# A change to a kernel

A Trainium2 kernel in raw Bass. Each change is traced through the code before it is run; then its result is given, and at the end why.

## The inputs

From the reference program:

~~~python
kernel_name = 'mk_gnn_resnorm_d2_gnn_r32_d3fb3a'
~~~

The reference program's inputs, by name, type and shape:

~~~text
x: float32 [3125, 128]
src: int32 [103125]
dst: int32 [103125]
edge_attr_64: float32 [103125, 64]
edge_weight: float32 [103125]
L1_gnn_W_node: float32 [128, 128]
L1_gnn_W_edge: float32 [128, 64]
L1_gnn_a: float32 [4, 96]
~~~

## The kernel

This version passes the check below. Parts that the changes do not touch are left out, as marked.

~~~python
from contextlib import ExitStack
import numpy as np
import concourse.bass as bass
from concourse import mybir
F32, BF16, I32 = mybir.dt.float32, mybir.dt.bfloat16, mybir.dt.int32
ALU, ACT = mybir.AluOpType, mybir.ActivationFunctionType
AX = mybir.AxisListType
P = 128
N, D, E, DE = 3125, 128, 103125, 64
H, HD = 4, 32
NB = -(-N // P)
NL = N - (NB - 1) * P
NP = NB * P
NT = -(-E // P)
EL = E - (NT - 1) * P
TR = 7
RW = TR * P
RF, RL = divmod(E, RW)
RR = RF + 1
TP = RR * TR
BT = 2 * NB + 1
BTP = BT + 1
HT = BTP // 2
SLOTS = P * NB * BT
REC = 8
SG = 62
SH = SG // 2
NG = NT // SG
assert NG * SG == NT and RR <= P and BT == 51 and HT == 26
LAYERS = 3
GW = D + 2 * H
TBL = NP + 2 * P
EPS = 1e-5
MW = D + H + 1
BANK = 512
BPB = BANK // P
RING = 5
NQ = BTP // BPB
TI = -(-HT // BPB)
HR, MR = 3, 4
assert NB % RING == 0 and NB % 6 == 1
def banks_of(n):
    return [list(range(s, min(s + BPB, n))) for s in range(0, n, BPB)]
def before(n, ring):
    if n >= ring:
        return NQ + n - ring + 1
    return max(m for m in range(NQ) if m % ring == n) + 1
def build(nc, x, src, dst, edge_attr, edge_weight, w_node, w_edge, att, out):
    ctx = ExitStack()
    slots = nc.dram_tensor("slots", (SLOTS + P, REC), F32, kind="Internal").ap()
    g_x = [nc.dram_tensor(f"g_x{l}", (TBL, D), F32, kind="Internal").ap() for l in range(LAYERS + 1)]
    g_h = nc.dram_tensor("g_h", (TBL, GW), F32, kind="Internal").ap()
    g_max = nc.dram_tensor("g_max", (TBL, H), F32, kind="Internal").ap()
    g_sum = nc.dram_tensor("g_sum", (TBL, MW), F32, kind="Internal").ap()
    turned = nc.dram_tensor("turned", (NB, P, BTP, 2, P), BF16, kind="Internal").ap()
    adj = nc.dram_tensor("adj", (NB, P, NP), F32, kind="Internal").ap()
    with ctx:
        def sb(name, shape, dt, c=ctx):
            return c.enter_context(nc.sbuf_tensor(name, shape, dt))
        def sem(name):
            return ctx.enter_context(nc.semaphore(name))
        ident = sb("ident", [P, P], F32)
# ... lines 63 to 67 left out
        cur = sb("cur", [P, NB, D], F32)
        acc = sb("acc", [P, NB, D], F32)
# ... lines 70 to 81 left out
        xs = sb("xs", [P, NB, D], F32, early)
# ... lines 83 to 102 left out
            ea = sb("ea", [P, 2, SH, 2, DE], F32, c)
            eaT = sb("eaT", [P, 2, BANK], F32, c)
        with ExitStack() as c:
            r3 = sb("r3", [P, 2, HT, REC], F32, c)
            oh_d, oh_s = sb("oh_d", [P, 2, P, HT], BF16, c), sb("oh_s", [P, 2, P, HT], BF16, c)
            oh_w = sb("oh_w", [P, 2, 3, P, HT], BF16, c)
            loc = sb("loc", [P, 2, 2, HT], BF16, c)
            wsp = sb("wsp", [P, 2, 3, HT], BF16, c)
            wres = sb("wres", [P, 2, 2, HT], F32, c)
            arow = sb("arow", [P, NP], F32, c)
            tb = sb("tb", [P, 2, HT, 2, P], BF16, c)
        with ExitStack() as c:
            ablk = sb("ablk", [P, RING, NP], F32, c)
            stage = sb("stage", [P, RING, D], F32, c)
            curT = sb("curT", [P, NP], F32, c)
        early.close()
        with ExitStack() as c:
            hsp = sb("hsp", [P, NB, 3, D + 2 * H], BF16, c)
            r6 = sb("r6", [P, 3, BTP, REC], F32, c)
# ... lines 122 to 151 left out
            g_tmp = sb("g_tmp", [P, H, P], F32, c)
            g_a, g_b = sb("g_a", [P, GW], F32, c), sb("g_b", [P, GW], F32, c)
            g_old, g_msg, g_new = sb("g_old", [P, GW], F32, c), sb("g_msg", [P, GW], F32, c), sb("g_new", [P, GW], F32, c)
            g_s = sb("g_s", [P, 4, H], F32, c)
            g_m, g_e = sb("g_m", [P, NB, H], F32, c), sb("g_e", [P, NB, H], F32, c)
        g_num = ablk[:, 0:2, :].rearrange("p r n -> p (r n)")[:, 0:NB * MW].rearrange("p (b n) -> p b n", b=NB)
        hx = ablk[:, 0:2, :].rearrange("p r n -> p (r n)")[:, 0:NB * (D + 2 * H)].rearrange("p (b n) -> p b n", b=NB)
        HG, MG = (0, 1, 3), (7, 4)
        CUTS, DCUTS = (2, 4, 6), (2, 4, 6)
        bank = [ctx.enter_context(nc.psum_tensor(f"bank{i}", [P, BANK], F32)) for i in range(8)]
        names = """consts clears ld_idx ld_w ld_x zeroed ea0 ea1 first_ready base_ready ahead_bc
            ahead_ready base_ps wt_ps wt_sb eaT_ps eaT_sb se_ps se_free rec_se place_ready place_ps place_sb
            place_free rec_ready staged armed half0 half1 landed need_ready block_in upto_sb upto_ps edge_done
            r3a r3b r3_free0 r3_free1 oh_ready oh_used0 oh_used1 row_ps row_free row_sb diag_ps row_add adj_out
            a0 a1 a2 a3 a4 a_used0 a_used1 a_used2 a_used3 a_used4 stage_sb stage_free lay_ps lay_sb lay_T cur_sb
            x1_ready x1T_ps x1T_sb h_ps h_sb h_split
            r6_in0 r6_in1 r6_in2 rT_in0 rT_in1 rT_in2 r6_free d6_ready dlr_ready d16_ready turn_ps turn_sb turn_out0 turn_out1 at_ps at_sb atT_ps z_sb zT_ps zs_sb v_ps m_sb emn_sb mg_ps arg_sb ex_sb
            flag_ready bad_sb bad_ps key_bc2 g_init g_ld g_zeroed g_x0 g_keys g_bc g_in0 g_in1 g_in2 g_in3 g_in4 g_armed g_msgs g_arg g_ex g_tot g_news g_out
            g_done g_back g_backed g_hx g_hr g_fin g_emn
            hg_ps msg_sb msg_used num_free y_sb outs rs_var rs_std""".split()
        s = {n: sem(n) for n in names}
        e_rows = lambda t: t[0:RF * RW].rearrange("(r w) -> r w", w=RW)
        e_rest = lambda t: t[RF * RW:E].rearrange("(r w) -> r w", r=1)
        ANY_LAYERS = [("spmm", g_x[l], g_x[l + 1], 2) for l in range(LAYERS)]
        ANY_ATT = [("max", g_h, g_max, 3), ("sum", g_h, g_sum, 3)]
# ... lines 177 to 179 left out
        def _(sp):
# ... lines 181 to 184 left out
            for h in range(H):
                sp.dma_start(acat[h * HD:(h + 1) * HD, :, h], att[h, :].rearrange("(k d) -> d k", k=3),
                             allow_slow_non_contiguous=True).then_inc(s["ld_w"], 16)
            sp.dma_start(wn[:, :], w_node).then_inc(s["ld_w"], 16)
            for k in range(2):
                sp.dma_start(we2[:, k, :], w_edge).then_inc(s["ld_w"], 16)
            def load_attr(g, buf, tiles=SH, last=0):
                view = edge_attr[bass.ds(g * (SG * P), SG * P), :] if not last else None
                if view is not None:
# ... lines 194 to 196 left out
                else:
# ... lines 198 to 204 left out
                    e0 += (SH - 1) * P
                    sp.dma_start(ea[0:EL, buf, SH - 1, 1, :], edge_attr[e0:E, :]).then_inc(s[f"ea{buf}"], 16)
            load_attr(0, 0)
            load_attr(1, 1)
# ... lines 209 to 211 left out
            sp.dma_start(xs[:, 0:NB - 1, :], x[0:(NB - 1) * P, :].rearrange("(b p) d -> p b d", p=P))\
                .then_inc(s["ld_x"], 16)
            sp.dma_start(xs[0:NL, NB - 1, :], x[(NB - 1) * P:N, :]).then_inc(s["ld_x"], 16)
            sp.dma_start(slots[0:SLOTS, :].rearrange("(p j t) f -> p j (t f)", p=P, j=NB),
                         zrec[:, :].rearrange("p (o n) -> p o n", o=1).broadcast_to([P, NB, BT * REC]))\
                .then_inc(s["zeroed"], 16)
            sp.dma_start(slots[SLOTS:SLOTS + P, :], zrec[:, 0:REC]).then_inc(s["zeroed"], 16)
            with sp.Fori(1, NG // 2) as g2:
                for buf in range(2):
                    sp.wait_ge(s["eaT_ps"], (g2 * 2 + (buf - 1)) * -(-SH // BPB))
                    load_attr(g2 * 2 + buf, buf)
            sp.wait_ge(s["eaT_ps"], (NG - 2) * -(-SH // BPB))
            load_attr(NG - 1, 0, last=1)
            all_slots = slots[0:SLOTS, :].rearrange("(p t) f -> p (t f)", p=P)
            def fast_layers():
                sp.wait_ge(s["need_ready"], 1)
                sp.wait_ge(s["edge_done"], 2)
                with sp.Fori(0, NB) as j:
                    sp.wait_ge(s["landed"], sp.value_load(need[0:1, bass.ds(j, 1)], min_val=1, max_val=2 * NG))
                    sp.sem_inc(s["block_in"], 1)
                    for c in range(2):
                        sp.wait_ge(s[f"r3_free{c}"], j + 1)
                        n = HT if c == 0 else HT - 1
                        sp.dma_start(r3[:, c, 0:n, :].rearrange("p t f -> p (t f)"),
                                     all_slots[:, bass.ds(j * (BT * REC) + c * HT * REC, n * REC)])\
                            .then_inc(s["r3a" if c == 0 else "r3b"], 16)
                for n in ("adj_out", "turn_out0", "turn_out1"):
                    sp.wait_ge(s[n], 16 * NB)
                with sp.Fori(0, LAYERS * NB // RING) as r:
                    for u in range(RING):
                        sp.wait_ge(s[f"a_used{u}"], r + 1)
                        sp.dma_start(ablk[:, u, :], adj[bass.ds((r % (NB // RING)) * RING + u, 1), :, :]
                                     .rearrange("o p n -> (o p) n")).then_inc(s[f"a{u}"], 16)
            def any_layers():
                sp.wait_ge(s["g_init"], 5)
                for a, t in ((g_src, src), (g_dst, dst)):
                    sp.dma_start(a[:, 0:NT - 1], t[0:(NT - 1) * P].rearrange("(t p) -> p t", p=P),
                                 allow_slow_non_contiguous=True).then_inc(s["g_ld"], 16)
                    sp.dma_start(a[0:EL, NT - 1:NT], t[(NT - 1) * P:E].rearrange("(p o) -> p o", o=1))\
                        .then_inc(s["g_ld"], 16)
                for t in g_x + [g_h, g_max, g_sum]:
                    w = t.shape[1]
                    sp.dma_start(t.rearrange("(p r) w -> p r w", p=P), g_zero[:, 0:w].rearrange("p (o w) -> p o w", o=1)
                                 .broadcast_to([P, TBL // P, w])).then_inc(s["g_zeroed"], 16)
                sp.wait_ge(s["g_zeroed"], 16 * (LAYERS + 4))
                sp.wait_ge(s["ld_x"], 64)
                sp.dma_start(g_x[0][0:NP, :].rearrange("(b p) d -> p b d", p=P), xs[:, :, :]).then_inc(s["g_x0"], 16)
                sp.wait_ge(s["g_done"], LAYERS * NT + 1)
                for l in range(LAYERS):
                    sp.dma_start(ablk[:, l, :].rearrange("p (b d) -> p b d", b=NB),
                                 g_x[l + 1][0:NP, :].rearrange("(b p) d -> p b d", p=P)).then_inc(s["g_back"], 16)
            def any_attention():
                sp.wait_ge(s["g_hx"], 1)
                sp.dma_start(g_h[0:NP, :].rearrange("(b p) d -> p b d", p=P), hx).then_inc(s["g_hr"], 16)
                sp.wait_ge(s["g_done"], len(passes) * NT + 1)
                sp.wait_ge(s["g_hr"], 16)
                sp.dma_start(g_num, g_sum[0:NP, :].rearrange("(b p) d -> p b d", p=P)).then_inc(s["g_fin"], 16)
                sp.dma_start(g_m[:, :, :], g_max[0:NP, :].rearrange("(b p) d -> p b d", p=P)).then_inc(s["g_fin"], 16)
            def fast_attention():
                sp.wait_ge(s["h_split"], 1)
                def load(j, n, b, turns=True):
                    sp.wait_ge(s["r6_free"], n + 1)
                    sp.dma_start(r6[:, b, 0:BT, :].rearrange("p t f -> p (t f)"),
                                 all_slots[:, bass.ds(j * (BT * REC), BT * REC)]).then_inc(s[f"r6_in{b}"], 16)
                    if turns:
                        sp.wait_ge(s["hg_ps"], (n + 1) * NQ)
                        for c in range(2):
                            sp.dma_start(rT[:, b, c * HT:(c + 1) * HT, :, :].rearrange("p t k n -> p (t k n)"),
                                         turned[bass.ds(j, 1), :, c * HT:(c + 1) * HT, :, :]
                                         .rearrange("o p t k n -> (o p) (t k n)")).then_inc(s[f"rT_in{b}"], 16)
# ... lines 282 to 302 left out
        def _(pool):
            pool.memset(src_i[:, :], -1).then_inc(s["clears"], 1)
            pool.memset(dst_i[:, :], NP - 1).then_inc(s["clears"], 1)
            pool.memset(acat[:, :, :], 0.0).then_inc(s["clears"], 1)
            pool.memset(zrec[:, :], 0.0).then_inc(s["clears"], 1)
            c = s["consts"]
            pool.memset(w_r[:, :], 0.0).then_inc(c, 1)
            pool.memset(ident[:, :], 0.0).then_inc(c, 1)
            pool.memset(identb[:, :], 0.0).then_inc(c, 1)
            pool.memset(ones[:, :], 1.0).then_inc(c, 1)
            pool.memset(upper[:, :], 1.0).then_inc(c, 1)
            pool.memset(xs[:, NB - 1, :], 0.0).then_inc(c, 1)
            pool.memset(trash[:, 1:2], 1.0).then_inc(c, 1)
            pool.memset(zerob[:, :], 0.0).then_inc(c, 1)
# ... lines 317 to 325 left out
                               pattern=[[0, 1]], channel_multiplier=-1).then_inc(c, 1)
            pool.iota(trash[:, 0:1], pattern=[[0, 1]], base=SLOTS, channel_multiplier=1,
                      allow_small_or_imprecise_dtypes=True).then_inc(c, 1)
            pool.iota(iota_n[:, :], pattern=[[1, P]], base=1, channel_multiplier=0,
                      allow_small_or_imprecise_dtypes=True).then_inc(c, 1)
            pool.iota(iota_nt[:, :, :], pattern=[[1, P], [0, BTP]], base=1, channel_multiplier=0,
                      allow_small_or_imprecise_dtypes=True).then_inc(c, 1)
            pool.wait_ge(s["zeroed"], 32)
            pool.wait_ge(s["rec_ready"], 1)
            def scatter(g, k):
                pool.tensor_copy(st_rec[:, k, :, :], rec[:, bass.ds(g * SG + k * SH, SH), :]).then_inc(s["staged"], 1)
                pool.tensor_copy(st_slot[:, k, :], slot_i[:, bass.ds(g * SG + k * SH, SH)]).then_inc(s["staged"], 1)
                pool.wait_ge(s["staged"], g * 4 + (2 * k + 2))
                pool.sem_inc(s["armed"], 1)
                for u in range(SH):
                    pool.indirect_dma_start(
                        out=slots, out_offset=bass.IndirectOffsetOnAxis(ap=st_slot[:, k, u:u + 1], axis=0),
                        in_=st_rec[:, k, u, :], in_offset=None).then_inc(s[f"half{k}"], 16)
            def fast_scatter():
                pool.wait_ge(s["rec_se"], 2)
                for k in range(2):
                    scatter(0, k)
                with pool.Fori(1, NG) as g:
                    pool.wait_ge(s["rec_se"], g + 2)
                    for k in range(2):
                        pool.wait_ge(s[f"half{k}"], g * (16 * SH))
                        pool.sem_inc(s["landed"], 1)
                        scatter(g, k)
                for k in range(2):
                    pool.wait_ge(s[f"half{k}"], NG * 16 * SH)
                    pool.sem_inc(s["landed"], 1)
            def any_tiles(k):
                kind, table, result, gathers = passes[k]
                n0 = k * NT
                with pool.Fori(0, NT) as t:
                    pool.wait_ge(s["g_keys"], t + (n0 + 1))
                    pool.sem_inc(s["g_armed"], 1)
                    def gather(rows, t_, col, w):
                        pool.indirect_dma_start(out=rows[:, 0:w], out_offset=None, in_=t_,
                                                in_offset=bass.IndirectOffsetOnAxis(ap=g_ki[:, col:col + 1], axis=0))\
                            .then_inc(s[f"g_in{k}"], 16)
                    gather(g_a, table, 0, table.shape[1])
                    if kind == "max":
                        gather(g_b, g_h, 1, GW)
                    elif kind == "sum":
                        gather(g_b, g_max, 1, H)
                    gather(g_old, result, 1, result.shape[1])
                    pool.wait_ge(s["g_news"], t + (n0 + 1))
                    pool.sem_inc(s["g_armed"], 1)
                    pool.indirect_dma_start(out=result, out_offset=bass.IndirectOffsetOnAxis(ap=g_so[:, 0:1], axis=0),
                                            in_=g_new[:, 0:result.shape[1]], in_offset=None).then_inc(s["g_out"], 16)
                    pool.wait_ge(s["g_out"], t * 16 + (n0 + 1) * 16)
                    pool.sem_inc(s["g_done"], 1)
            def any_layers():
                pool.wait_ge(s["edge_done"], 2)
                pool.memset(g_src[:, :], NP).then_inc(s["g_init"], 1)
                pool.memset(g_dst[:, :], NP).then_inc(s["g_init"], 1)
                pool.memset(g_zero[:, :], 0.0).then_inc(s["g_init"], 1)
                pool.memset(g_low[:, :], 1.0).then_inc(s["g_init"], 1)
                pool.iota(g_trash[:, :], pattern=[[0, 1]], base=NP + P, channel_multiplier=1,
                          allow_small_or_imprecise_dtypes=True).then_inc(s["g_init"], 1)
                pool.wait_ge(s["g_init"], 5)
                pool.affine_select(out=g_low[:, :], in_=g_low[:, :], compare_op=ALU.is_ge, fill=0.0, base=-1,
# ... lines 389 to 393 left out
            def any_attention():
                pool.wait_ge(s["g_hr"], 16)
                for k in range(LAYERS, len(passes)):
                    any_tiles(k)
# ... lines 398 to 405 left out
        def _(pe):
# ... lines 407 to 421 left out
            NC = len(chunks)
# ... lines 423 to 443 left out
            pe.wait_ge(s["bad_sb"], 1)
            pe.matmul(bank[3][:, 0:P], ones[:, :], diag[:, :], start=True, stop=True).then_inc(s["key_bc2"], 1)
            pe.wait_ge(s["bad_sb"], 2)
            pe.matmul(bank[4][:, 0:1], ones[:, :], bad[:, 3:4], start=True, stop=True).then_inc(s["bad_ps"], 1)
            pe.wait_ge(s["place_ready"], 1)
            for n in range(4 * TR):
# ... lines 450 to 452 left out
                a = (rank, w_r, src1, dst1)[f]
                pe.transpose(bank[n % 2][:, 0:P], a[:, b * P:(b + 1) * P], ident[:, :]).then_inc(s["place_ps"], 1)
            pe.wait_ge(s["upto_sb"], 1)
            pe.matmul(bank[2][:, 0:NB], ones[:, :], upto[:, :], start=True, stop=True).then_inc(s["upto_ps"], 1)
            with pe.Fori(1, NG // 2) as g2:
                for buf in range(2):
                    group(g2 * 2 + buf, buf, (g2 + 1) * 32)
            group(NG - 1, 0, NG // 2 * 32 + 48)
            def fast_layers():
                groups = banks_of(NB)
                pe.wait_ge(s["rec_se"], NG + 1)
                NG7 = len(groups)
                RB = 4
                def turn(j, c):
                    for k in range(TI):
                        n = c * TI + k
                        pe.wait_ge(s["turn_sb"], j * (2 * TI) + (n + 1))
                        for u in range(BPB * k, min(HT, BPB * (k + 1))):
                            for v, rows in enumerate((oh_d, oh_s)):
                                w = (u - BPB * k) * 2 + v
                                m = pe.transpose(bank[5 + n % 2][:, :].bitcast(BF16)[:, w * P:(w + 1) * P],
                                                 rows[:, c, :, u], identb[:, :])
                        m.then_inc(s["turn_ps"], 1)
                with pe.Fori(0, NB) as j:
                    for i in range(NB):
                        g = i // BPB
                        if i % BPB == 0:
                            last = max(n for n in range(NG7) if n % RB == g) if g < RB else NG7 + g - RB
                            pe.wait_ge(s["row_free"], j * NG7 + (last + 1))
                        n = 0
                        for t in (2 * i, 2 * i + 1):
                            c, u = divmod(t, HT)
                            if u == 0:
                                pe.wait_ge(s["oh_ready"], j * 2 + (c + 1))
                            for k in range(3):
                                m = pe.matmul(bank[g % RB][:, i % BPB * P:(i % BPB + 1) * P], oh_d[:, c, :, u],
                                              oh_w[:, c, k, :, u], start=(n == 0), stop=(n == 5))
                                n += 1
                        if i == groups[g][-1]:
                            m.then_inc(s["row_ps"], 1)
                        elif 2 * i + 1 == HT - 1:
                            turn(j, 0)
                    pe.wait_ge(s["row_add"], j + 1)
                    for k in range(3):
                        m = pe.matmul(bank[7][:, 0:P], oh_d[:, 1, :, BT - 1 - HT], oh_w[:, 1, k, :, BT - 1 - HT],
                                      start=(k == 0), stop=(k == 2))
                    m.then_inc(s["diag_ps"], 1)
                    turn(j, 1)
                with pe.Fori(0, LAYERS) as l:
                    pe.wait_ge(s["row_sb"], NB * len(groups))
                    pe.wait_ge(s["turn_sb"], NB * (2 * TI) + 2)
                    pe.wait_ge(s["cur_sb"], l * len(groups) + 1)
                    for g, bs in enumerate(groups):
                        pe.matmul(bank[g][:, 0:len(bs) * P], zerob[:, 0:P], zerob[:, 0:len(bs) * P], start=True, stop=False)
                    with pe.Fori(0, NB // RING) as r:
                        for u in range(RING):
                            pe.wait_ge(s[f"a{u}"], (l * (NB // RING) + r + 1) * 16)
                            pe.wait_ge(s["stage_sb"], l * NB + r * RING + (u + 1))
                            for g, bs in enumerate(groups):
                                w = len(bs) * P
                                m = pe.matmul(bank[g][:, 0:w], stage[:, u, :], ablk[:, u, g * BANK:g * BANK + w],
# ... lines 514 to 518 left out
                    for g, bs in enumerate(groups):
                        pe.wait_ge(s["lay_sb"], l * len(groups) + (g + 1))
                        for k, b in enumerate(bs):
                            m = pe.transpose(bank[g][:, k * P:(k + 1) * P], curT[:, b * P:(b + 1) * P], ident[:, :])
                        m.then_inc(s["lay_T"], 1)
            def any_tiles(k):
                kind = passes[k][0]
                w = {"spmm": D, "max": H * P, "sum": MW}[kind]
                n0 = k * NT
                with pe.Fori(0, NT) as t:
                    pe.wait_ge(s["g_keys"], t + (n0 + 1))
                    pe.matmul(bank[0][:, 0:P], ones[:, :], g_diag[:, 0, :], start=True, stop=True).then_inc(s["g_bc"], 1)
                    pe.wait_ge(s["g_msgs"], t + (n0 + 1))
                    if kind == "max":
                        m = pe.matmul(bank[1][:, :], ones[:, :], g_diag[:, :, :].rearrange("p h n -> p (h n)"), start=True, stop=True)
                    else:
                        m = pe.matmul(bank[1][:, 0:w], g_same[:, :], g_msg[:, 0:w], start=True, stop=True)
                    m.then_inc(s["g_tot"], 1)
            def any_layers():
                for k in range(LAYERS):
                    any_tiles(k)
            def any_attention():
                for k in range(LAYERS, len(passes)):
                    any_tiles(k)
# ... lines 543 to 554 left out
            W = D + 2 * H
# ... lines 556 to 566 left out
            def block_rows(j):
                return hsp[:, bass.ds(j, 1), :, :].rearrange("p o k n -> p (o k) n")
            def src_rows(t, j):
                return hsp[:, t // 2, :, :] if t < BT - 1 else block_rows(j)
            def gather_h(j, b, q):
                pe.wait_ge(s["msg_sb"], (j * NQ + before(q, HR)) * 2)
                for v in range(BPB):
                    t = BPB * q + v
                    if t < BT:
                        for k in range(3):
                            m = pe.matmul(bank[HG[q % HR]][:, v * P:(v + 1) * P], rT[:, b, t, 1, :],
                                          src_rows(t, j)[:, k, 0:D], start=(k == 0), stop=(k == 2))
                m.then_inc(s["hg_ps"], 1)
            def sum_dst(j, b, q):
                if q == 0:
                    pe.wait_ge(s["num_free"], j + 1)
                pe.wait_ge(s["d6_ready"], j * NQ + (2 * NQ + q + 1))
                pe.wait_ge(s["msg_sb"], (j * NQ + (NQ + q + 1)) * 2)
                for v in range(BPB):
                    t = BPB * q + v
                    if t < BT:
                        m = pe.matmul(bank[2][:, 0:MW], d6[:, q % MR, v, :], msg[:, q % MR, v, :],
                                      start=(t == 0), stop=(t == BT - 1))
                m.then_inc(s["msg_used"], 1)
            def sums_of(j, b, lo, hi):
                for q in range(lo, hi):
                    if q < NQ:
                        gather_h(j, b, q)
                    if q >= HR - 1:
                        sum_dst(j, b, q - (HR - 1))
            def step(j, b, par, turn, sums=True):
                def sums_to(lo, hi):
                    if sums:
                        sums_of(j - 1, (b - 1) % 3, lo, hi)
# ... lines 601 to 634 left out
            def fast_attention():
                pe.sem_inc(s["hg_ps"], 3 * NQ)
                pe.sem_inc(s["msg_used"], NQ)
                step(0, 0, 0, 0, sums=False)
                with pe.Fori(0, NB // 6) as i:
                    for u in range(1, 7):
                        step(i * 6 + u, u % 3, u % 2, i * 2 + u // 3)
                sums_of(NB - 1, 0, 0, NQ + HR - 1)
# ... lines 643 to 647 left out
        def _(act):
            act.sem_inc(s["rec_se"], 1)
            act.sem_inc(s["row_free"], len(banks_of(NB)))
            act.sem_inc(s["turn_sb"], 2)
# ... lines 652 to 658 left out
            act.drain()
            act.nop().then_inc(s["wt_sb"], 1)
            NC = -(-SH // BPB)
            def group(g):
                for ci in range(NC):
                    act.wait_ge(s["eaT_ps"], g * NC + (ci + 1))
                    w = (min(SH, BPB * (ci + 1)) - BPB * ci) * P
                    act.copy(eaT[:, ci % 2, 0:w], bank[5 + ci % 2][:, 0:w]).then_inc(s["eaT_sb"], 1)
                act.wait_ge(s["se_ps"], g + 1)
                act.copy(rec[:, bass.ds(g * SG, SG), H:2 * H].rearrange("p (k u) f -> p u k f", k=2),
                         bank[7][:, 0:SH * 2 * H].rearrange("p (u k f) -> p u k f", k=2, f=H)).then_inc(s["rec_se"], 1)
            with act.Fori(0, NG // 2) as g2:
                for b in range(2):
                    group(g2 * 2 + b)
            group(NG - 1)
            act.nop().then_inc(s["edge_done"], 1)
            def fast_layers():
                groups = banks_of(NB)
                NG7 = len(groups)
                def turn(j, c, first):
                    if not first:
                        act.wait_ge(s[f"turn_out{c}"], j * 16)
                    for k in range(TI):
                        act.wait_ge(s["turn_ps"], j * (2 * TI) + (c * TI + k + 1))
                        n = min(HT, BPB * (k + 1)) - BPB * k
                        act.copy(tb[:, c, BPB * k:BPB * k + n, :, :].rearrange("p t k n -> p (t k n)"),
                                 bank[5 + (c * TI + k) % 2][:, :].bitcast(BF16)[:, 0:n * 2 * P]).then_inc(s["turn_sb"], 1)
                    act.drain()
                    act.sem_inc(s[f"oh_used{c}"], 1)
                    act.wait_ge(s["turn_sb"], j * (2 * TI) + ((c + 1) * TI + 2))
                    act.dma_start(turned[bass.ds(j, 1), :, c * HT:(c + 1) * HT, :, :].rearrange("o p t k n -> (o p) (t k n)"),
                                  tb[:, c, :, :, :].rearrange("p t k n -> p (t k n)")).then_inc(s[f"turn_out{c}"], 16)
                def row(j, first=False):
                    if not first:
                        act.wait_ge(s["adj_out"], j * 16)
                    for g, bs in enumerate(groups):
                        if g == HT // 2 // BPB:
                            turn(j, 0, first)
                        act.wait_ge(s["row_ps"], j * NG7 + (g + 1))
                        act.copy(arow[:, g * BANK:g * BANK + len(bs) * P], bank[g % 4][:, 0:len(bs) * P])
                        act.drain()
                        act.nop().then_inc(s["row_free"], 1)
                        act.nop().then_inc(s["row_sb"], 1)
                    act.wait_ge(s["row_add"], j + 2)
                    act.dma_start(adj[bass.ds(j, 1), :, :].rearrange("o p n -> (o p) n"), arow[:, :])\
                        .then_inc(s["adj_out"], 16)
                    turn(j, 1, first)
                row(0, first=True)
                with act.Fori(1, NB) as j:
                    row(j)
                with act.Fori(0, LAYERS) as l:
                    act.wait_ge(s["cur_sb"], l * len(groups) + 1)
                    with act.Fori(0, NB // RING) as r:
                        for u in range(RING):
                            act.wait_ge(s[f"a_used{u}"], l * (NB // RING) + r + 1)
                            act.copy(stage[:, u, :], cur[:, bass.ds(r * RING + u, 1), :].rearrange("p o n -> p (o n)"))\
                                .then_inc(s["stage_sb"], 1)
                    for g, bs in enumerate(groups):
                        act.wait_ge(s["lay_ps"], l * len(groups) + (g + 1))
                        act.copy(curT[:, g * BANK:g * BANK + len(bs) * P], bank[g][:, 0:len(bs) * P]).then_inc(s["lay_sb"], 1)
            def any_attention():
                with act.Fori(0, NT) as t:
                    act.wait_ge(s["g_arg"], t + 1)
                    act.activation(g_s[:, 2, :], g_s[:, 1, :], ACT.Exp).then_inc(s["g_ex"], 1)
                act.wait_ge(s["g_fin"], 32)
                act.activation(g_e[:, :, :], g_m[:, :, :], ACT.Exp, scale=-1.0).then_inc(s["g_emn"], 1)
# ... lines 725 to 731 left out
            for g, bs in enumerate(groups):
                act.wait_ge(s["x1T_ps"], g + 1)
                act.copy(curT[:, g * BANK:g * BANK + len(bs) * P], bank[g][:, 0:len(bs) * P]).then_inc(s["x1T_sb"], 1)
            W = D + 2 * H
            for g in range(-(-NB // 3)):
                n = min(NB, 3 * g + 3) - 3 * g
                act.wait_ge(s["h_ps"], g + 1)
                act.copy(hx[:, 3 * g:3 * g + n, :].rearrange("p b n -> p (b n)"), bank[g % 8][:, 0:n * W]).then_inc(s["h_sb"], 1)
            act.wait_ge(s["h_split"], 1)
            def rows_of(j, par):
                act.wait_ge(s["d16_ready"], j + 1)
                for q in range(NQ):
                    act.wait_ge(s["msg_used"], j * NQ + before(q, MR))
                    act.copy(d6[:, q % MR, :, :], d16[:, par, :, BPB * q:BPB * (q + 1)].rearrange("p n t -> p t n"))\
                        .then_inc(s["d6_ready"], 1)
            def sums_of(j):
                act.wait_ge(s["msg_used"], (j + 2) * NQ)
                act.copy(acc[:, bass.ds(j, 1), :].rearrange("p o n -> p (o n)"), bank[2][:, 0:D])
                act.copy(dens[:, bass.ds(j, 1), :].rearrange("p o h -> p (o h)"), bank[2][:, D:MW])
                act.drain()
                act.sem_inc(s["num_free"], 1)
            def step(j, b, par, sums=True):
                if sums:
                    rows_of(j - 1, 1 - par)
                act.wait_ge(s["m_sb"], j + 1)
                act.activation(emn[:, bass.ds(j, 1), :].rearrange("p o h -> p (o h)"), mm[:, 0, :], ACT.Exp, scale=-1.0)\
                    .then_inc(s["emn_sb"], 1)
                if sums:
                    sums_of(j - 1)
                act.wait_ge(s["arg_sb"], j + 1)
                act.activation(ex[:, b, 0:BT, 0:H], me[:, 0:BT, :], ACT.Exp).then_inc(s["ex_sb"], 1)
            def fast_attention():
                act.sem_inc(s["num_free"], 1)
                act.sem_inc(s["d6_ready"], 2 * NQ)
                step(0, 0, 0, sums=False)
                with act.Fori(0, NB // 6) as i:
                    for u in range(1, 7):
                        step(i * 6 + u, u % 3, u % 2)
                rows_of(NB - 1, 0)
                sums_of(NB - 1)
# ... lines 772 to 778 left out
        def _(dve):
# ... lines 780 to 923 left out
            dve.drain()
            dve.nop().then_inc(s["need_ready"], 1)
            dve.nop().then_inc(s["edge_done"], 1)
            def fast_layers():
                dve.wait_ge(s["edge_done"], 2)
# ... lines 929 to 931 left out
                def one_hots(j, c):
                    dve.wait_ge(s["r3a" if c == 0 else "r3b"], j * 16 + 16)
                    r = r3[:, c, :, :]
                    dve.tensor_copy(loc[:, c, 0, :], r[:, :, 1])
                    dve.tensor_copy(loc[:, c, 1, :], r[:, :, 2])
                    dve.tensor_copy(wsp[:, c, 0, :], r[:, :, 0])
                    dve.drain()
                    dve.tensor_tensor(wres[:, c, 0, :], r[:, :, 0], wsp[:, c, 0, :], ALU.subtract)
                    dve.drain()
                    dve.nop().then_inc(s[f"r3_free{c}"], 1)
                    dve.tensor_copy(wsp[:, c, 1, :], wres[:, c, 0, :])
                    dve.drain()
                    dve.tensor_tensor(wres[:, c, 1, :], wres[:, c, 0, :], wsp[:, c, 1, :], ALU.subtract)
                    dve.drain()
                    dve.tensor_copy(wsp[:, c, 2, :], wres[:, c, 1, :])
                    dve.wait_ge(s[f"oh_used{c}"], j)
                    dve.tensor_tensor(oh_s[:, c, :, :], iota_h, tall(loc[:, c, 0, :]), ALU.is_equal)
                    dve.tensor_tensor(oh_d[:, c, :, :], iota_h, tall(loc[:, c, 1, :]), ALU.is_equal)
                    dve.drain()
                    for k in range(3):
                        dve.tensor_tensor(oh_w[:, c, k, :, :], oh_s[:, c, :, :], tall(wsp[:, c, k, :]), ALU.mult)
                    dve.drain()
                    dve.nop().then_inc(s["oh_ready"], 1)
                def add_diagonal(j):
                    dve.wait_ge(s["row_sb"], (j + 1) * len(banks_of(NB)))
                    dve.wait_ge(s["diag_ps"], j + 1)
                    a = arow[:, bass.ds(j * P, P)]
                    dve.tensor_tensor(a, a, bank[7][:, 0:P], ALU.add)
                    dve.drain()
                    dve.nop().then_inc(s["row_add"], 1)
                one_hots(0, 0)
                one_hots(0, 1)
                with dve.Fori(1, NB) as j:
                    one_hots(j, 0)
                    add_diagonal(j - 1)
                    one_hots(j, 1)
                add_diagonal(NB - 1)
                groups = banks_of(NB)
                NGR = len(groups)
                dve.tensor_copy(cur[:, :, :], xs[:, :, :])
                dve.tensor_scalar(acc[:, :, :], xs[:, :, :], 2.0, None, ALU.mult)
                dve.drain()
                dve.nop().then_inc(s["cur_sb"], 1)
                for l in range(LAYERS):
                    for g, bs in enumerate(groups):
                        n = len(bs)
                        dve.wait_ge(s["lay_T"], l * NGR + (g + 1))
                        dve.tensor_copy(cur[:, bs[0]:bs[0] + n, :].rearrange("p b n -> p (b n)"), bank[g][:, 0:n * P])
                        dve.tensor_tensor(acc[:, bs[0]:bs[0] + n, :].rearrange("p b n -> p (b n)"),
                                          acc[:, bs[0]:bs[0] + n, :].rearrange("p b n -> p (b n)"), bank[g][:, 0:n * P], ALU.add)
                        dve.drain()
                        dve.nop().then_inc(s["cur_sb"], 1)
            def any_tiles(k):
                kind = passes[k][0]
                n0 = k * NT
                gathers = passes[k][3]
                ia, ib = (g_dst, g_src) if kind == "spmm" else (g_src, g_dst)
                key, lead, shift, place = (g_key[:, c:c + 1] for c in range(4))
                with dve.Fori(0, NT) as t:
# ... lines 991 to 1104 left out
            RH = HT * H
            def take_records(b, turn):
                dve.wait_ge(s[f"r6_in{b}"], turn * 16 + 16)
                dve.tensor_copy(loc6[:, b, :], r6[:, b, :, 2])
                dve.tensor_copy(dlr[:, :, :], r6[:, b, :, 2:3].broadcast_to([P, BTP, H]))
                dve.drain()
                dve.sem_inc(s["dlr_ready"], 1)
            def one_hot(j, b, par):
                dve.wait_ge(s["d6_ready"], j * NQ + NQ)
                dve.tensor_tensor(d16[:, par, :, :], iota_nt[:, :, :],
                                  loc6[:, b, :].rearrange("p (o t) -> p o t", o=1).broadcast_to([P, P, BTP]),
                                  ALU.is_equal).then_inc(s["d16_ready"], 1)
# ... lines 1117 to 1130 left out
            def sum_parts(b0, b1):
                for lo, hi, k in ((0, 40, b0), (40, BT, b1)):
                    dve.tensor_reduce(sc2[:, lo:hi, :], bank[k][:, 0:(hi - lo) * 3 * H]
                                      .rearrange("p (t k h) -> p t h k", k=3, h=H), AX.X, ALU.add)
                dve.drain()
            def step(j, b, par, after, sums=True):
                def msgs(lo, hi):
                    if sums:
                        messages(j - 1, (b - 1) % 3, lo, hi)
# ... lines 1140 to 1236 left out
INPUTS = ["x", "src", "dst", "edge_attr_64", "edge_weight", "L1_gnn_W_node", "L1_gnn_W_edge", "L1_gnn_a"]
def kernel(**inputs):
# ... lines 1239 to 1242 left out
    for name in INPUTS:
        a = np.ascontiguousarray(inputs[name])
        arrays[f"in_{name}"] = a
        args.append(nc.dram_tensor(f"in_{name}", a.shape, mybir.dt.from_np(a.dtype), kind="ExternalInput").ap())
    out = nc.dram_tensor("out", (N, D), F32, kind="ExternalOutput").ap()
# ... lines 1248 to 1251 left out
~~~

## The check

Each version is built for the chip and then run in the instruction-level simulator with its race detector on. The run must end, and the outputs must be finite and agree with the reference within bounds. A version can fail by a data race, a semaphore race, a deadlock, NaN or inf, wrong values, a read of memory that it has not written, or a refusal by the build. The simulator fills memory that was never written with NaN and refuses most reads of bytes that still belong to an earlier tile. The race detector takes semaphore waits and drains, with what follows from them, as order. Queue order serves between TensorE's matmuls and transposes, except in the row-tile case below; on another engine it does not order a compute instruction's write after an earlier compute instruction's read, whatever the distance. It also counts as data races, when nothing orders them, two engines on one PSUM bank and 32-partition quadrant, reads included; two matmuls from different row tiles of one tiling mode into one bank and quadrant; and two Pool instructions in which different Q7 cores both read or both write the same 16 partitions, the cores being counted from each operand's start partition. A wait on an engine's compute instruction covers its earlier compute instructions. Most reads of SBUF or PSUM bytes last written under another tensor's name are refused, padding included.

## Change 1, to the kernel above

~~~diff
--- before.py
+++ after.py
@@ -37,6 +37,7 @@
 RING = 5
 NQ = BTP // BPB
 TI = -(-HT // BPB)
+RB = 3
 HR, MR = 3, 4
 assert NB % RING == 0 and NB % 6 == 1
 def banks_of(n):
@@ -109,7 +110,8 @@
             loc = sb("loc", [P, 2, 2, HT], BF16, c)
             wsp = sb("wsp", [P, 2, 3, HT], BF16, c)
             wres = sb("wres", [P, 2, 2, HT], F32, c)
-            arow = sb("arow", [P, NP], F32, c)
+            arow0 = sb("arow0", [P, NP], F32, c)
+            xst = sb("xst", [P, 2, D], F32, c)
             tb = sb("tb", [P, 2, HT, 2, P], BF16, c)
         with ExitStack() as c:
             ablk = sb("ablk", [P, RING, NP], F32, c)
@@ -158,11 +160,15 @@
         hx = ablk[:, 0:2, :].rearrange("p r n -> p (r n)")[:, 0:NB * (D + 2 * H)].rearrange("p (b n) -> p b n", b=NB)
         HG, MG = (0, 1, 3), (7, 4)
         CUTS, DCUTS = (2, 4, 6), (2, 4, 6)
+        cols = lambda a: a[:, :, :].rearrange("p b d -> p (b d)")
+        arow = (arow0[:, :], cols(cur))
+        y1 = cols(acc)
         bank = [ctx.enter_context(nc.psum_tensor(f"bank{i}", [P, BANK], F32)) for i in range(8)]
         names = """consts clears ld_idx ld_w ld_x zeroed ea0 ea1 first_ready base_ready ahead_bc
             ahead_ready base_ps wt_ps wt_sb eaT_ps eaT_sb se_ps se_free rec_se place_ready place_ps place_sb
             place_free rec_ready staged armed half0 half1 landed need_ready block_in upto_sb upto_ps edge_done
-            r3a r3b r3_free0 r3_free1 oh_ready oh_used0 oh_used1 row_ps row_free row_sb diag_ps row_add adj_out
+            r3a r3b r3_free0 r3_free1 oh_ready oh_used0 oh_used1 row_ps row_free row_sb diag_ps row_add adj_out0 adj_out1
+            xst_sb l1_ps l1_free
             a0 a1 a2 a3 a4 a_used0 a_used1 a_used2 a_used3 a_used4 stage_sb stage_free lay_ps lay_sb lay_T cur_sb
             x1_ready x1T_ps x1T_sb h_ps h_sb h_split
             r6_in0 r6_in1 r6_in2 rT_in0 rT_in1 rT_in2 r6_free d6_ready dlr_ready d16_ready turn_ps turn_sb turn_out0 turn_out1 at_ps at_sb atT_ps z_sb zT_ps zs_sb v_ps m_sb emn_sb mg_ps arg_sb ex_sb
@@ -235,9 +241,12 @@
                         sp.dma_start(r3[:, c, 0:n, :].rearrange("p t f -> p (t f)"),
                                      all_slots[:, bass.ds(j * (BT * REC) + c * HT * REC, n * REC)])\
                             .then_inc(s["r3a" if c == 0 else "r3b"], 16)
-                for n in ("adj_out", "turn_out0", "turn_out1"):
-                    sp.wait_ge(s[n], 16 * NB)
-                with sp.Fori(0, LAYERS * NB // RING) as r:
+                sp.wait_ge(s["adj_out0"], 16 * (NB - NB // 2))
+                sp.wait_ge(s["adj_out1"], 16 * (NB // 2))
+                for c in range(2):
+                    sp.wait_ge(s[f"turn_out{c}"], 16 * NB)
+                sp.wait_ge(s["l1_ps"], (NB + 1) * len(banks_of(NB)))
+                with sp.Fori(0, (LAYERS - 1) * NB // RING) as r:
                     for u in range(RING):
                         sp.wait_ge(s[f"a_used{u}"], r + 1)
                         sp.dma_start(ablk[:, u, :], adj[bass.ds((r % (NB // RING)) * RING + u, 1), :, :]
@@ -332,7 +341,7 @@
                       allow_small_or_imprecise_dtypes=True).then_inc(c, 1)
             pool.wait_ge(s["zeroed"], 32)
             pool.wait_ge(s["rec_ready"], 1)
-            def scatter(g, k):
+            def scatter(g, k, before_landed=None):
                 pool.tensor_copy(st_rec[:, k, :, :], rec[:, bass.ds(g * SG + k * SH, SH), :]).then_inc(s["staged"], 1)
                 pool.tensor_copy(st_slot[:, k, :], slot_i[:, bass.ds(g * SG + k * SH, SH)]).then_inc(s["staged"], 1)
                 pool.wait_ge(s["staged"], g * 4 + (2 * k + 2))
@@ -341,19 +350,19 @@
                     pool.indirect_dma_start(
                         out=slots, out_offset=bass.IndirectOffsetOnAxis(ap=st_slot[:, k, u:u + 1], axis=0),
                         in_=st_rec[:, k, u, :], in_offset=None).then_inc(s[f"half{k}"], 16)
+                    if u == 7 and before_landed is not None:
+                        pool.wait_ge(s[f"half{1 - k}"], before_landed)
+                        pool.sem_inc(s["landed"], 1)
             def fast_scatter():
                 pool.wait_ge(s["rec_se"], 2)
-                for k in range(2):
-                    scatter(0, k)
+                scatter(0, 0)
+                scatter(0, 1, 16 * SH)
                 with pool.Fori(1, NG) as g:
                     pool.wait_ge(s["rec_se"], g + 2)
-                    for k in range(2):
-                        pool.wait_ge(s[f"half{k}"], g * (16 * SH))
-                        pool.sem_inc(s["landed"], 1)
-                        scatter(g, k)
-                for k in range(2):
-                    pool.wait_ge(s[f"half{k}"], NG * 16 * SH)
-                    pool.sem_inc(s["landed"], 1)
+                    scatter(g, 0, g * (16 * SH))
+                    scatter(g, 1, (g + 1) * (16 * SH))
+                pool.wait_ge(s["half1"], NG * 16 * SH)
+                pool.sem_inc(s["landed"], 1)
             def any_tiles(k):
                 kind, table, result, gathers = passes[k]
                 n0 = k * NT
@@ -462,7 +471,6 @@
                 groups = banks_of(NB)
                 pe.wait_ge(s["rec_se"], NG + 1)
                 NG7 = len(groups)
-                RB = 4
                 def turn(j, c):
                     for k in range(TI):
                         n = c * TI + k
@@ -473,7 +481,15 @@
                                 m = pe.transpose(bank[5 + n % 2][:, :].bitcast(BF16)[:, w * P:(w + 1) * P],
                                                  rows[:, c, :, u], identb[:, :])
                         m.then_inc(s["turn_ps"], 1)
-                with pe.Fori(0, NB) as j:
+                def first_product(j, par):
+                    pe.wait_ge(s["row_add"], j + 2)
+                    pe.wait_ge(s["xst_sb"], j + 1)
+                    for g, bs in enumerate(groups):
+                        pe.wait_ge(s["l1_free"], j * NG7 + (g + NG7 - 1 if g >= 2 else (NG7 - g)))
+                        pe.matmul(bank[3 + g % 2][:, 0:len(bs) * P], xst[:, par, :],
+                                  arow[par][:, g * BANK:g * BANK + len(bs) * P], start=True, stop=True)\
+                            .then_inc(s["l1_ps"], 1)
+                def row(j, par, first=False):
                     for i in range(NB):
                         g = i // BPB
                         if i % BPB == 0:
@@ -492,16 +508,29 @@
                             m.then_inc(s["row_ps"], 1)
                         elif 2 * i + 1 == HT - 1:
                             turn(j, 0)
+                            if not first:
+                                first_product(j - 1, 1 - par)
                     pe.wait_ge(s["row_add"], j + 1)
                     for k in range(3):
                         m = pe.matmul(bank[7][:, 0:P], oh_d[:, 1, :, BT - 1 - HT], oh_w[:, 1, k, :, BT - 1 - HT],
                                       start=(k == 0), stop=(k == 2))
                     m.then_inc(s["diag_ps"], 1)
                     turn(j, 1)
-                with pe.Fori(0, LAYERS) as l:
-                    pe.wait_ge(s["row_sb"], NB * len(groups))
-                    pe.wait_ge(s["turn_sb"], NB * (2 * TI) + 2)
-                    pe.wait_ge(s["cur_sb"], l * len(groups) + 1)
+                pe.sem_inc(s["l1_ps"], NG7)
+                row(0, 0, first=True)
+                with pe.Fori(0, NB // 2) as i:
+                    row(i * 2 + 1, 1)
+                    row(i * 2 + 2, 0)
+                first_product(NB - 1, 0)
+                pe.wait_ge(s["l1_free"], (NB + 1) * NG7)
+                pe.wait_ge(s["row_sb"], NB * NG7)
+                pe.wait_ge(s["turn_sb"], NB * (2 * TI) + 2)
+                for g, bs in enumerate(groups):
+                    for k, b in enumerate(bs):
+                        m = pe.transpose(bank[g][:, k * P:(k + 1) * P], acc[:, b, :], ident[:, :])
+                    m.then_inc(s["lay_T"], 1)
+                with pe.Fori(0, LAYERS - 1) as l:
+                    pe.wait_ge(s["cur_sb"], (l + 1) * NG7)
                     for g, bs in enumerate(groups):
                         pe.matmul(bank[g][:, 0:len(bs) * P], zerob[:, 0:P], zerob[:, 0:len(bs) * P], start=True, stop=False)
                     with pe.Fori(0, NB // RING) as r:
@@ -688,26 +717,30 @@
                     act.wait_ge(s["turn_sb"], j * (2 * TI) + ((c + 1) * TI + 2))
                     act.dma_start(turned[bass.ds(j, 1), :, c * HT:(c + 1) * HT, :, :].rearrange("o p t k n -> (o p) (t k n)"),
                                   tb[:, c, :, :, :].rearrange("p t k n -> p (t k n)")).then_inc(s[f"turn_out{c}"], 16)
-                def row(j, first=False):
+                def row(j, par, turn_no, first=False):
                     if not first:
-                        act.wait_ge(s["adj_out"], j * 16)
+                        act.wait_ge(s["l1_ps"], j * NG7)
+                    act.copy(xst[:, par, :], xs[:, bass.ds(j, 1), :].rearrange("p o n -> p (o n)")).then_inc(s["xst_sb"], 1)
                     for g, bs in enumerate(groups):
                         if g == HT // 2 // BPB:
                             turn(j, 0, first)
                         act.wait_ge(s["row_ps"], j * NG7 + (g + 1))
-                        act.copy(arow[:, g * BANK:g * BANK + len(bs) * P], bank[g % 4][:, 0:len(bs) * P])
+                        act.copy(arow[par][:, g * BANK:g * BANK + len(bs) * P], bank[g % RB][:, 0:len(bs) * P])
                         act.drain()
                         act.nop().then_inc(s["row_free"], 1)
                         act.nop().then_inc(s["row_sb"], 1)
+                    turn(j, 1, first)
                     act.wait_ge(s["row_add"], j + 2)
-                    act.dma_start(adj[bass.ds(j, 1), :, :].rearrange("o p n -> (o p) n"), arow[:, :])\
-                        .then_inc(s["adj_out"], 16)
-                    turn(j, 1, first)
-                row(0, first=True)
-                with act.Fori(1, NB) as j:
-                    row(j)
-                with act.Fori(0, LAYERS) as l:
-                    act.wait_ge(s["cur_sb"], l * len(groups) + 1)
+                    act.dma_start(adj[bass.ds(j, 1), :, :].rearrange("o p n -> (o p) n"), arow[par])\
+                        .then_inc(s[f"adj_out{par}"], 16)
+                    if not first:
+                        act.wait_ge(s[f"adj_out{1 - par}"], turn_no * 16 + 16)
+                row(0, 0, 0, first=True)
+                with act.Fori(0, NB // 2) as i:
+                    row(i * 2 + 1, 1, i)
+                    row(i * 2 + 2, 0, i)
+                with act.Fori(0, LAYERS - 1) as l:
+                    act.wait_ge(s["cur_sb"], (l + 1) * NG7)
                     with act.Fori(0, NB // RING) as r:
                         for u in range(RING):
                             act.wait_ge(s[f"a_used{u}"], l * (NB // RING) + r + 1)
@@ -952,33 +985,51 @@
                         dve.tensor_tensor(oh_w[:, c, k, :, :], oh_s[:, c, :, :], tall(wsp[:, c, k, :]), ALU.mult)
                     dve.drain()
                     dve.nop().then_inc(s["oh_ready"], 1)
-                def add_diagonal(j):
-                    dve.wait_ge(s["row_sb"], (j + 1) * len(banks_of(NB)))
+                groups = banks_of(NB)
+                NGR = len(groups)
+                def add_diagonal(j, par):
+                    dve.wait_ge(s["row_sb"], (j + 1) * NGR)
                     dve.wait_ge(s["diag_ps"], j + 1)
-                    a = arow[:, bass.ds(j * P, P)]
+                    a = arow[par][:, bass.ds(j * P, P)]
                     dve.tensor_tensor(a, a, bank[7][:, 0:P], ALU.add)
                     dve.drain()
                     dve.nop().then_inc(s["row_add"], 1)
+                def sum_first(j, first=False):
+                    for g, bs in enumerate(groups):
+                        dve.wait_ge(s["l1_ps"], j * NGR + (NGR + g + 1))
+                        b, a = bank[3 + g % 2][:, 0:len(bs) * P], y1[:, g * BANK:g * BANK + len(bs) * P]
+                        if first:
+                            dve.tensor_copy(a, b).then_inc(s["l1_free"], 1)
+                        else:
+                            dve.tensor_tensor(a, a, b, ALU.add).then_inc(s["l1_free"], 1)
+                    dve.drain()
+                dve.sem_inc(s["l1_free"], NGR)
                 one_hots(0, 0)
                 one_hots(0, 1)
-                with dve.Fori(1, NB) as j:
+                def row(j, par, first=False):
                     one_hots(j, 0)
-                    add_diagonal(j - 1)
+                    add_diagonal(j - 1, 1 - par)
                     one_hots(j, 1)
-                add_diagonal(NB - 1)
-                groups = banks_of(NB)
-                NGR = len(groups)
-                dve.tensor_copy(cur[:, :, :], xs[:, :, :])
-                dve.tensor_scalar(acc[:, :, :], xs[:, :, :], 2.0, None, ALU.mult)
-                dve.drain()
-                dve.nop().then_inc(s["cur_sb"], 1)
+                    sum_first(j - 1, first)
+                row(1, 1, first=True)
+                row(2, 0)
+                with dve.Fori(1, NB // 2) as i:
+                    row(i * 2 + 1, 1)
+                    row(i * 2 + 2, 0)
+                add_diagonal(NB - 1, 0)
+                sum_first(NB - 1)
+                dve.wait_ge(s["adj_out1"], 16 * (NB // 2))
                 for l in range(LAYERS):
                     for g, bs in enumerate(groups):
                         n = len(bs)
                         dve.wait_ge(s["lay_T"], l * NGR + (g + 1))
-                        dve.tensor_copy(cur[:, bs[0]:bs[0] + n, :].rearrange("p b n -> p (b n)"), bank[g][:, 0:n * P])
-                        dve.tensor_tensor(acc[:, bs[0]:bs[0] + n, :].rearrange("p b n -> p (b n)"),
-                                          acc[:, bs[0]:bs[0] + n, :].rearrange("p b n -> p (b n)"), bank[g][:, 0:n * P], ALU.add)
+                        part = lambda a: a[:, bs[0]:bs[0] + n, :].rearrange("p b n -> p (b n)")
+                        dve.tensor_copy(part(cur), bank[g][:, 0:n * P])
+                        if l == 0:
+                            dve.scalar_tensor_tensor(out=part(acc), in0=part(xs), scalar=2.0, in1=bank[g][:, 0:n * P],
+                                                     op0=ALU.mult, op1=ALU.add)
+                        else:
+                            dve.tensor_tensor(part(acc), part(acc), bank[g][:, 0:n * P], ALU.add)
                         dve.drain()
                         dve.nop().then_inc(s["cur_sb"], 1)
             def any_tiles(k):
~~~

### Trace

**Step 1. Hunks.**
- `RB = 3` becomes global; adjacency rows rotate over banks 0..2.
- `arow` becomes `arow0`; `xst` is new, 2*128*4 = 1024 bytes per partition.
- `arow = (arow0[:, :], cols(cur))` and `y1 = cols(acc)` reuse `cur` and `acc`.
- Semaphores: `adj_out` splits into `adj_out0` and `adj_out1`; `xst_sb`, `l1_ps` and `l1_free` are new.
- SP: new waits before `ablk`, and the loop covers `LAYERS - 1`.
- Pool: the `landed` wait moves to after the eighth DMA of the other half.
- PE: `first_product` uses banks 3 and 4, then `acc` is transposed into banks 0..6; two layers remain.
- ACT: copies `xst`, alternates row buffers, and moves `turn(j, 1)` before the `row_add` wait.
- DVE: `sum_first`, a new end of row, and a fused first update of `acc`.

Constants: NB = 25, NG7 = 7 (six groups of four blocks, one of one), NG = 13, SH = 31, NB // 2 = 12.

**Step 2. Row banks with RB = 3.** `row_free` starts at 7. For g = 0, `last` = max{0,3,6} = 6, so the wait is 7j+7, all of row j-1. g = 1 gives 7j+5 (group 4 of row j-1) and g = 2 gives 7j+6 (group 5). For g = 3 the wait is 7j+8, group 0 of row j; for g = 6 it is 7j+11, group 3. ACT reads `bank[g % RB]`, the same bank. The rotation is exact.

**Step 3. Product banks 3 and 4.** `dve.sem_inc(s["l1_free"], NGR)` gives 7. For g = 0 the wait is 7j+7: group 6 of product j-1, the last user of bank 3. For g = 1 it is 7j+6: group 5, the last on bank 4. For g >= 2 it is 7j+g+6, group g-2 of product j. DVE waits `l1_ps` at 7j+8+g, which is this group after the initial 7. At j = 0, g = 2 the value is 8, met by the first copy of `sum_first(0)`.
Could an older reader of banks 3 and 4 be in flight? The `row_add` and `xst_sb` waits cover earlier DVE and ACT instructions.

**Step 4. Contents of `arow` and `xst`.** `row_add` must start at 1, since the row 0 diagonal waits for 1. `first_product(j)` waits j+2, so `add_diagonal(j)` is complete; `xst_sb` at j+1 covers copy j.
ACT row j waits `l1_ps` >= 7j, which is 7 plus products 0..j-2. Row 2 waits 14, so product 0 has stopped reading `xst[:, 0]` and `arow[0]`.
The DMA reader: row 1 ends with `adj_out0` >= 16 (row 0's store), row 2 with `adj_out1` >= 16 (row 1's), row 3 with `adj_out0` >= 32. Row j therefore starts after store j-2, and each split semaphore has one store in flight.

**Step 5. Can the reordered queues lock up?** Take row j = 1. PE does groups 0..2, block 12 and `turn(1,0)`, then `first_product(0)`, needing `row_add` 2. DVE reaches `add_diagonal(0)` after `one_hots(1,0)`, whose `oh_used0` >= 1 comes from ACT's `turn(0,0)`. Its `row_sb` 7 and `diag_ps` 1 come from row 0.
PE then needs `l1_free` 8, so DVE must pass `one_hots(1,1)`, which waits `oh_used1` >= 1. ACT supplies it in `turn(0,1)`, now before ACT's `row_add` wait. With the product done, PE goes on to block 13.
ACT row 1 waits `l1_ps` 7, already there. At its end ACT needs `row_add` 3, from DVE row 2 after `one_hots(2,0)`; that needs only `turn(1,0)`. A middle row such as 12 shifts all counts equally.
For row 24, ACT's final `row_add` 26 is met by `add_diagonal(NB - 1, 0)`. No cycle is found.

**Step 6. Ends of the loops.** PE runs row 0 and rows 1..24; DVE runs rows 1, 2 and 3..24, then the last diagonal and sum. `l1_free` ends at 7+25*7 = 182 = (NB+1)*NG7, and `l1_ps` ends at 182, SP's wait. `adj_out0` receives 13 stores, 208 = 16*(25-12); `adj_out1` receives 12, 192.

**Step 7. The first product's meaning.** The matmul gives out[d,n] = sum over p of x[p,d]*A[p,n]. DVE adds it into `y1`, whose 25*128 columns match NP. Every group of product 0 is a copy, so unwritten `acc` is not read. Each `sum_first` drains before the next update. Transposing `acc[:, b, :]` gives node rows, the old `cur` after layer one. `scalar_tensor_tensor` forms 2*xs + y1, as the removed pair did. It has one SBUF and one PSUM tensor input, both fp32, which is legal.

**Step 8. Reusing `acc`, `cur` and banks 0..6.** Before the transposes PE waits `l1_free` 182 (`acc`, banks 3 and 4), `row_sb` 175 (banks 0..2) and `turn_sb` 352 (banks 5 and 6). DVE overwrites `acc` group g only after its `lay_T`. `cur` last held row 23: its store is covered by DVE's `adj_out1` wait, its PE read by `lay_T`.
Banks next get zero matmuls after `cur_sb` 7, then 14, each with all seven groups consumed. `lay_T` is 7 then 14 then 21, matching l = 0, 1, 2.

**Step 9. Overlaid SBUF.** `ablk` takes 64000 bytes, `stage` 2560, `curT` 12800. In the sibling context `oh_w` spans roughly 28288 to 68224 and `arow0` 69160 to 81960. Does `stage` hit a live store source? It falls inside `oh_w`, whose PE and DVE accesses precede `cur_sb` 7. `curT` does overlap `arow0`, but ACT writes it after `lay_ps`, hence after PE consumed `ablk`, which SP loads after `adj_out0` 208. For `ablk`, SP's `l1_ps` 182 also covers PE's one-hot reads. The kilobyte added is small; the full total cannot be formed.

**Step 10. Remaining layers.** SP's loop is 2*25//5 = 10 trips, matching PE and ACT with l = 0, 1. `stage_sb`, `a{u}` and `lay_ps` keep their formulas. `cur_sb` now totals 21 instead of 22; waits on it in omitted lines cannot be checked.

**Step 11. Pool scatter.** `scatter(g,1)` waits `half0` >= (g+1)*496, exactly all issued, which frees half 0 staging for group g+1. `scatter(g,0)` waits `half1` >= g*496 before half 1 staging is rewritten. `landed` is 1+24+1 = 26 = 2*NG, in the old order. The final `half1` wait closes the last half.

**Step 12. ACT's new read of `xs`.** Row 0 copies `xs` with no adjacent `ld_x` wait. Any wait on `ld_x` by DVE, PE or ACT is in omitted code. The printed path does pass ACT through PE's `se_ps`, so an upstream wait could order it. The printed lines show no fault.

**Step 13. Weighing.** No printed line yields a race, a deadlock or a wrong sum. The riskiest new access is ACT overwriting `arow[par]` and `xst` under product j-2, closed by `act.wait_ge(s["l1_ps"], j * NG7)`; residual doubt is the unseen order of `xs` and `cur_sb`. The forecast is that the version passes.

Verdict before the run: it passes the check (chance of passing: 82 in 100).

### Result

The version passed the check.

## Why change 1 passed

A near version failed with a data race:

~~~text
RaceCondition: Single-core race (core 0)
WRITE(cur) without proper synchronization with prior op READ(cur) that updates adj_out1 to 192, but this WRITE only waited on adj_out1 >= 176. The prior op is SDMA packets on HWDGE queue of Activation (qActDynamicHW) engines 0,1,2,3,4,5,6,7,8,9,10,11,12,13,14,15 (#71 on engine 0).
[cut]
~~~

From that version to this one:

~~~diff
--- before.py
+++ after.py
@@ -1019,4 +1019,5 @@
                 add_diagonal(NB - 1, 0)
                 sum_first(NB - 1)
+                dve.wait_ge(s["adj_out1"], 16 * (NB // 2))
                 for l in range(LAYERS):
                     for g, bs in enumerate(groups):
~~~

The change makes `cur` the odd row buffer: `arow = (arow0[:, :], cols(cur))`. The last odd row is 23, and its store to `adj` is the twelfth on `adj_out1`, raising it to 192. After the last `sum_first`, DVE writes `cur` with `dve.tensor_copy(part(cur), bank[g][:, 0:n * P])`. The store must have finished reading by then.

Nothing else tells DVE so. ACT waits for 176 at the end of row 22 (`turn_no` 10) and for 192 only at the end of row 24 (`turn_no` 11). By then it has sent all of the row's `row_sb` and `turn_sb` increments. PE's `lay_T` rests on those and on `l1_free`, so it carries 176 at most. SP's own wait for 192 sends DVE nothing before this write.

`dve.wait_ge(s["adj_out1"], 16 * (NB // 2))` supplies the missing 192. The near version differs in that line alone, and its message matches: WRITE(cur) against READ(cur) by a DMA on the Activation queue, with 192 needed and 176 waited for.

The rule comes from the message and the check. The DMA page of the Trainium skill agrees that only the full completion count shows that a DMA is done.

On a chip. No chip run of this version is shown, and a pass in the simulator leaves that open.

The trace in hindsight. The forecast was right. Step 8 decided it: "its store is covered by DVE's `adj_out1` wait", the line whose absence raced. It did not derive the 176 that DVE would otherwise hold.

Step 5 is false in "that needs only `turn(1,0)`": `one_hots(2,0)` also waits for `r3a` >= 48, and DVE passes `sum_first(0)` first. The cycle check still holds.

Step 13 ranked the `l1_ps` guard on the row buffers highest; that wait covers PE's reads, not the store.

Steps 10 and 12 met left-out lines; the simulator pass settles the doubts about `cur_sb` and about ACT's read of `xs` there.

To carry over. When a change makes an existing tensor a DMA source as well, find the last store from it and check that the next writer's own engine waits for, or is handed, that store's full count; a wait on the issuing engine placed after its last signal does not reach the writer.
